# A change to a kernel

A Trainium2 kernel in raw Bass. Each change is traced through the code before it is run; then its result is given, and at the end why.

## The inputs

From the reference program:

~~~python
kernel_name = 'mk_gps_d1_gnn_r32_32dc75'
~~~

The reference program's inputs, by name, type and shape:

~~~text
x: float32 [96, 1024]
src: int32 [3072]
dst: int32 [3072]
edge_type_5: int32 [3072]
L0_gnn_edge_type_weights: float32 [4]
L0_gnn_wq: float32 [1024, 1024]
L0_gnn_bq: float32 [1024]
L0_gnn_wk: float32 [1024, 1024]
L0_gnn_bk: float32 [1024]
L0_gnn_wv: float32 [1024, 1024]
L0_gnn_bv: float32 [1024]
L0_gnn_wiq: float32 [1024, 1024]
L0_gnn_biq: float32 [1024]
L0_gnn_wik: float32 [1024, 1024]
L0_gnn_bik: float32 [1024]
L0_gnn_wiv: float32 [1024, 1024]
L0_gnn_biv: float32 [1024]
L0_gnn_wo: float32 [1024, 1024]
L0_gnn_bo: float32 [1024]
L0_mix_qkv_w: float32 [1024, 3072]
L0_mix_qkv_b: float32 [3072]
L0_mix_out_w: float32 [1024, 1024]
L0_mix_out_b: float32 [1024]
L0_mix_w1: float32 [1024, 128]
L0_mix_b1: float32 [128]
L0_mix_w2: float32 [128, 1024]
L0_mix_b2: float32 [1024]
L0_mix_g1: float32 [1024]
L0_mix_be1: float32 [1024]
L0_mix_g2: float32 [1024]
L0_mix_be2: float32 [1024]
L0_ffn_rhs: float32 [1024, 1024]
~~~

## The kernel

This version passes the check below. Parts that the changes do not touch are left out, as marked.

~~~python
from contextlib import ExitStack
import concourse.bass as bass
from concourse import mybir
F32 = mybir.dt.float32
BF16 = mybir.dt.bfloat16
I32 = mybir.dt.int32
ALU = mybir.AluOpType
ACT = mybir.ActivationFunctionType
AX = mybir.AxisListType
P = 128
N = 96
D = 1024
KT = D // P
H = 16
HD = D // H
E = 3072
EC = E // P
HALF = 512
TPB = KT // 2
LN_EPS = 1e-5
ATTN_EPS = 1e-6
ABSMAX_FLOOR = 1e-12
INT8_MAX = 127.0
ROUND = 1.5 * 2.0 ** 23
FAR = 1e30
DIGIT = 4
DIGIT0 = 80
ORDER = ["q", "mk", "mv", "mq", "k", "v", "q2", "ow", "k2", "v2", "w12", "wo"]
CHUNK = 2 * D
RING = 9
RHS_AFTER = 6
FIRST = {}
_n = 0
for _w in ORDER:
    FIRST[_w] = _n
    _n += 1 if _w == "w12" else 4
CHUNKS = _n
COLS = ["bq", "bk", "bv", "biq", "bik", "biv", "mqb", "mkb", "mvb", "outb", "g1", "be1", "g2", "be2"]
COL = {name: KT * i for i, name in enumerate(COLS)}
COL_B1 = KT * len(COLS)
NCOLS = COL_B1 + 1
def build(nc, x, weights, rhs, cols, rowbias, edge_cols, edge_rows, etw, out):
    assert CHUNKS % RING == 0
    with ExitStack() as ctx:
        sems = {}
        def ev(name):
            if name not in sems:
                sems[name] = ctx.enter_context(nc.semaphore(name))
            return sems[name]
        def sb(name, shape, dt=F32):
            return ctx.enter_context(nc.sbuf_tensor(name, shape, dt))
# ... lines 52 to 57 left out
        base_rows = sb("base_rows", [N, D])
# ... lines 59 to 73 left out
        cols_sb = sb("cols_sb", [P, NCOLS])
        rowb = sb("rowb", [2, D])
        hT = sb("hT", [P, N])
# ... lines 77 to 80 left out
        ones = sb("ones", [P, P])
# ... lines 82 to 85 left out
        edge_i = sb("edge_i", [P, 3, EC], I32)
# ... lines 87 to 93 left out
        etw_sb = sb("etw_sb", [N, 4])
# ... lines 95 to 100 left out
        ecode = sb("ecode", [N, N], I32)
        ecodef = sb("ecodef", [N, N])
        absent = sb("absent", [N, N])
        mask = sb("mask", [N, N])
        mtmp = sb("mtmp", [N, N])
        z_sb = sb("z_sb", [P, KT])
        stats = sb("stats", [N, 4, 2, 6])
        mv = sb("mv", [N, 4, 2])
        sd = sb("sd", [N, 4])
        rstd = sb("rstd", [N, 4])
        smax = sb("smax", [N, H])
        ssum = sb("ssum", [N, H])
        rsum = sb("rsum", [N, H])
        lscale = sb("lscale", [N, 4])
        ramax = sb("ramax", [P, 2, 256])
        rinv = sb("rinv", [P, 2, 256])
        rscale = sb("rscale", [P, D])
        q8T = sb("q8T", [P, KT, N], BF16)
        eps = sb("eps", [N, 1])
        warm = sb("warm", [N, 1])
        y1T, owT = xnT, expT
        q2T, k2T, aT = mqT, mkT, vT
# ... lines 123 to 125 left out
        x1_rows, xl_rows = xn_rows, ln_rows
        q_rows = mv_rows[:, 0:D // 2].bitcast(BF16)
        probsT = late[0:N, 0:H * N].rearrange("p (h n) -> p h n", h=H)
        v2_rows = late[0:N, H * N:H * N + D]
        keyrow = late[0:2, 0:E // 2].bitcast(BF16)
        src_hot = late[:, E // 2:E // 2 + EC * N // 2].bitcast(BF16).rearrange("p (c n) -> p c n", c=EC)
        edge_row_i = rhs_q[:, :, :].rearrange("p a b -> p (a b)")[0:2, 0:2 * E].bitcast(I32)
        bank = [ctx.enter_context(nc.psum_tensor(f"bank{i}", [P, HALF], F32)) for i in range(8)]
        def slot(w, q):
            return ring[:, (FIRST[w] + q) % RING, :]
        def chunk_count(w, q):
            return FIRST[w] + q + 1
        def tiles(b):
            return bank[b][:, 0:TPB * N].rearrange("p (j n) -> p j n", j=TPB)
        def col(name, j0, j1):
            return cols_sb[:, COL[name] + j0:COL[name] + j1]
        def spread(ap, n):
            return ap.unsqueeze(2).to_broadcast([ap.shape[0], ap.shape[1], n])
        def group_heads(g):
            return range(8 * (g // 2) + g % 2, 8 * (g // 2) + 8, 2)
        block = ctx.enter_context(nc.Block())
        @block.sync
        def _(sp):
            sp.dma_start(x_rows[:, :], x).then_inc(ev("x_loaded"), 16)
            sp.dma_start(rowb[:, :], rowbias).then_inc(ev("rowb_loaded"), 16)
            for s in range(RING):
                sp.dma_start(ring[:, s, :], weights[s]).then_inc(ev(f"slot_full{s}"), 16)
            with sp.Fori(1, CHUNKS // RING) as r:
                for s in range(RING):
                    sp.wait_ge(ev("chunk_done"), r * RING + (s + 1 - RING))
                    sp.dma_start(ring[:, s, :], weights[bass.ds(r * RING + s, 1)].rearrange("a p n -> (a p) n"))\
                        .then_inc(ev(f"slot_full{s}"), 16)
            for h in range(2):
                sp.wait_ge(ev("out_ready"), h + 1)
                sp.dma_start(out[:, h * HALF:(h + 1) * HALF], x1_rows[:, h * HALF:(h + 1) * HALF])\
                    .then_inc(ev("out_stored"), 16)
            sp.wait_ge(ev("out_stored"), 32)
        @block.gpsimd
        def _(pool):
            pool.memset(ident[:, :], 0.0).then_inc(ev("zeros"), 1)
            pool.memset(identb[:, :], 0.0).then_inc(ev("zeros"), 1)
            pool.memset(upper[:, :], 1.0).then_inc(ev("zeros"), 1)
            pool.wait_ge(ev("zeros"), 3)
            pool.affine_select(out=ident[:, :], in_=ident[:, :], compare_op=ALU.not_equal, fill=1.0, base=0,
                               pattern=[[-1, P]], channel_multiplier=1).then_inc(ev("ident"), 1)
            pool.affine_select(out=identb[:, :], in_=identb[:, :], compare_op=ALU.not_equal, fill=1.0, base=0,
                               pattern=[[-1, P]], channel_multiplier=1).then_inc(ev("identb"), 1)
            pool.affine_select(out=upper[:, :], in_=upper[:, :], compare_op=ALU.is_ge, fill=0.0, base=-1,
                               pattern=[[1, P]], channel_multiplier=-1).then_inc(ev("upper"), 1)
            pool.iota(node_iota[:, :], [[1, N]], base=0, channel_multiplier=0,
                      allow_small_or_imprecise_dtypes=True).then_inc(ev("node_iota"), 1)
            pool.iota(digit_exp[:, :], [[DIGIT, EC]], base=DIGIT0, channel_multiplier=0).then_inc(ev("digit_exp"), 1)
            pool.wait_ge(ev("edge_rows_loaded"), 16)
            pool.tensor_copy(keyrow, edge_row_i).then_inc(ev("keyrow"), 1)
            pool.wait_ge(ev("edge_cols_loaded"), 16)
            pool.tensor_copy(edge_f[:, :, :], edge_i[:, :, :]).then_inc(ev("edge_f"), 1)
            pool.wait_ge(ev("x_loaded"), 16)
            pool.wait_ge(ev("rowbias_out"), 2)
            pool.tensor_tensor(base_rows[:, :], x_rows[:, :], base_rows[:, :], ALU.add).then_inc(ev("base0"), 1)
            pool.wait_ge(ev("chunk_done"), RHS_AFTER)
            for c in range(2):
                pool.dma_start(rhs_stage[:, c, :], rhs[c]).then_inc(ev(f"rhs_full{c}"), 16)
            for c in range(4):
                pool.wait_ge(ev("rhs_pmax"), c + 1)
                pool.partition_all_reduce(ramax[:, c % 2, :], ramax[:, c % 2, :], P,
                                          bass.bass_isa.ReduceOp.max).then_inc(ev("rhs_amax"), 1)
                if c + 2 < 4:
                    pool.wait_ge(ev("rhs_rounded"), c + 1)
                    pool.dma_start(rhs_stage[:, c % 2, :], rhs[c + 2]).then_inc(ev(f"rhs_full{c % 2}"), 16)
            pool.wait_ge(ev("base0"), 1)
            pool.wait_ge(ev("y1_rows"), 2)
            pool.tensor_tensor(base_rows[:, :], base_rows[:, :], y1_rows[:, :], ALU.add).then_inc(ev("base"), 1)
        @block.scalar
        def _(act):
            A = nc.scalar
            act.dma_start(edge_row_i, edge_rows).then_inc(ev("edge_rows_loaded"), 16)
            act.dma_start(edge_i[:, :, :], edge_cols).then_inc(ev("edge_cols_loaded"), 16)
            act.dma_start(cols_sb[:, :], cols).then_inc(ev("cols_loaded"), 16)
            act.dma_start(etw_sb[:, :], etw).then_inc(ev("etw_loaded"), 16)
            def deviation(i):
                act.wait_ge(ev("ln_stats"), i + 1)
                A.activation(sd[:, i:i + 1], mv[:, i, 1:2], ACT.Sqrt, bias=eps[:, :]).then_inc(ev("ln_sd"), 1)
            def add_bias(banks, h, dst, bias, name):
                for j in range(TPB * h, TPB * h + TPB):
                    ins = A.activation(dst[:, j, :], tiles(banks[h])[:, j % TPB, :], ACT.Identity,
                                       bias=col(bias, j, j + 1))
                ins.then_inc(ev(name), 1)
            def drain_T(w, banks, dst, bias, name):
                for h in range(2):
                    act.wait_ge(ev("chunk_done"), chunk_count(w, 2 * h + 1))
                    add_bias(banks, h, dst, bias, name)
            def copy_rows(dst, banks, ready, name):
                for h in range(2):
                    act.wait_ge(ev(ready), h + 1)
                    A.activation(dst[:, h * HALF:(h + 1) * HALF], bank[banks[h]][0:N, :], ACT.Copy).then_inc(ev(name), 1)
            def round_rhs(c):
                act.wait_ge(ev("rhs_scaled"), c + 1)
                st = rhs_stage[:, c % 2, :]
                A.activation(st, st, ACT.Copy, bias=ROUND).then_inc(ev("rhs_magic"), 1)
                act.wait_ge(ev("rhs_magic"), c + 1)
                A.activation(rhs_q[:, c, :], st, ACT.Copy, bias=-ROUND).then_inc(ev("rhs_rounded"), 1)
            act.wait_ge(ev("eps_set"), 1)
            A.activation(warm[:, :], eps[:, :], ACT.Sqrt).then_inc(ev("warm"), 1)
            deviation(0)
            act.wait_ge(ev("xn_tr"), 2)
            A.activation(xnT[:, TPB:KT, :], tiles(1), ACT.Copy).then_inc(ev("xnT_b"), 1)
            deviation(1)
            copy_rows(base_rows, (6, 7), "rowbias_ps", "rowbias_out")
            act.wait_ge(ev("etw_loaded"), 16)
            A.activation(sp_a[:, :], etw_sb[:, :], ACT.Abs).then_inc(ev("etw_abs"), 1)
            act.wait_ge(ev("etw_abs"), 1)
            A.activation(sp_b[:, :], sp_a[:, :], ACT.Exp, scale=-1.0).then_inc(ev("etw_exp"), 1)
            act.wait_ge(ev("etw_exp"), 1)
            A.activation(sp_a[:, :], sp_b[:, :], ACT.Ln, bias=1.0).then_inc(ev("etw_ln"), 1)
            act.wait_ge(ev("cols_loaded"), 16)
            drain_T("q", (2, 3), qT, "bq", "qT")
            drain_T("mk", (0, 1), mkT, "mkb", "mkT")
            act.wait_ge(ev("mk_neg"), 1)
            A.activation(expT[:, :, :], negT[:, :, :], ACT.Exp).then_inc(ev("mk_exp"), 1)
            drain_T("mv", (2, 3), mvT, "mvb", "mvT")
            copy_rows(kf_rows, (4, 5), "kf_tr", "kf_rows")
            copy_rows(mv_rows, (6, 7), "mv_tr", "mv_rows")
            drain_T("mq", (0, 1), mqT, "mqb", "mqT")
            act.wait_ge(ev("mq_neg"), 1)
            A.activation(expT[:, :, :], negT[:, :, :], ACT.Exp).then_inc(ev("mq_exp"), 1)
            round_rhs(0)
# ... lines 252 to 261 left out
            for g in range(4):
                act.wait_ge(ev("scores_shifted"), g + 1)
                hs = group_heads(g)
                pg = probs[:, hs[0]:hs[-1] + 1:2, :]
                A.activation(pg, pg, ACT.Exp).then_inc(ev("probs_exp"), 1)
            act.wait_ge(ev("h_ps"), 1)
            A.activation(hT[:, :], bank[2][:, 0:N], ACT.Gelu, bias=cols_sb[:, COL_B1:COL_B1 + 1]).then_inc(ev("hT"), 1)
            act.wait_ge(ev("hT"), 1)
            A.activation(warm[:, :], eps[:, :], ACT.Sqrt).then_inc(ev("warm"), 1)
            act.wait_ge(ev("chunk_done"), chunk_count("v2", 3))
            for h in range(2):
                A.activation(v2_rows[:, h * HALF:(h + 1) * HALF], bank[h][0:N, :], ACT.Copy).then_inc(ev("v2_rows"), 1)
            for h in range(2):
                act.wait_ge(ev("pv_ps"), h + 1)
                add_bias((0, 1), h, aT, "biv", "aT")
            deviation(3)
            for h in range(2):
                cs = slice(h * HALF, (h + 1) * HALF)
                act.wait_ge(ev("lq_magic"), h + 1)
                A.activation(q_rows[:, cs], xl_rows[:, cs], ACT.Copy, bias=-ROUND).then_inc(ev("q_rows"), 1)
            act.wait_ge(ev("q8_tr"), 2)
            A.activation(q8T[:, TPB:KT, :], bank[5][:, 0:TPB * N // 2].bitcast(BF16)
                         .rearrange("p (j n) -> p j n", j=TPB), ACT.Copy).then_inc(ev("q8T_b"), 1)
        @block.vector
        def _(dve):
            V = nc.vector
            def norm_stats(i, h, src):
                V.bn_stats(stats[:, i, h, :], src[:, h * HALF:(h + 1) * HALF]).then_inc(ev("bn"), 1)
            def norm_mean(i):
                dve.wait_ge(ev("bn"), 2 * i + 2)
                V.bn_aggr(mv[:, i, :], stats[:, i, :, :]).then_inc(ev("ln_stats"), 1)
            def norm_rstd(i):
                dve.wait_ge(ev("ln_sd"), i + 1)
                V.reciprocal(rstd[:, i:i + 1], sd[:, i:i + 1]).then_inc(ev("ln_rstd"), 1)
                dve.wait_ge(ev("ln_rstd"), i + 1)
            def layer_norm(i, src, dst, ready, values):
                for h in range(2):
                    dve.wait_ge(ev(ready), values[h])
                    norm_stats(i, h, src)
                norm_mean(i)
                norm_rstd(i)
                V.tensor_scalar(dst, src, mv[:, i, 0:1], rstd[:, i:i + 1], ALU.subtract, ALU.mult)\
                    .then_inc(ev("ln_done"), 1)
            def affine_T(banks, dst, g, b, ps_ready, name):
                for h in range(2):
                    js = slice(TPB * h, TPB * (h + 1))
                    dve.wait_ge(ev(ps_ready), h + 1)
                    V.tensor_tensor(dst[:, js, :], tiles(banks[h]), spread(col(g, js.start, js.stop), N), ALU.mult)\
                        .then_inc(ev(name + "_g"), 1)
                    dve.wait_ge(ev(name + "_g"), h + 1)
                    V.tensor_tensor(dst[:, js, :], dst[:, js, :], spread(col(b, js.start, js.stop), N), ALU.add)\
                        .then_inc(ev(name), 1)
            def features(src, neg, exp, ready, name):
                dve.wait_ge(ev(ready), 2)
                V.tensor_scalar(neg[:, :, :], src[:, :, :], 0.0, None, ALU.min).then_inc(ev(name + "_neg"), 1)
                dve.wait_ge(ev(name + "_exp"), 1)
                V.scalar_tensor_tensor(src[:, :, :], src[:, :, :], 0.0, exp[:, :, :], ALU.max, ALU.add)\
                    .then_inc(ev(name + "_feat"), 1)
            V.memset(eps[:, :], LN_EPS).then_inc(ev("eps_set"), 1)
            V.memset(ones[:, :], 1.0).then_inc(ev("ones"), 1)
            V.memset(keyw[:, :], 1.0).then_inc(ev("keyw0"), 1)
            V.memset(blockm[:, :], 0.0).then_inc(ev("blockm0"), 1)
# ... lines 324 to 339 left out
            esrc, edst, etype = (edge_f[:, i, :] for i in range(3))
            V.scalar_tensor_tensor(keyc[:, :], esrc, float(P), edst, ALU.mult, ALU.add).then_inc(ev("keyc"), 1)
            V.tensor_scalar(is0[:, :], etype, 0.0, 4.0, ALU.is_equal, ALU.mult).then_inc(ev("is0"), 1)
            dve.wait_ge(ev("digit_exp"), 1)
            V.tensor_scalar(digit[:, :], digit_exp[:, :], 23, None, ALU.logical_shift_left).then_inc(ev("digit"), 1)
            dve.wait_ge(ev("is0"), 1)
            V.tensor_tensor(code[:, :], etype, is0[:, :], ALU.add).then_inc(ev("code"), 1)
            dve.wait_ge(ev("code"), 1)
            dve.wait_ge(ev("digit"), 1)
            V.tensor_tensor(code[:, :], code[:, :], digit[:, :].bitcast(F32), ALU.mult).then_inc(ev("code"), 1)
            dve.wait_ge(ev("cols_loaded"), 16)
            affine_T((4, 5), lnT, "g1", "be1", "lnx_tr", "lnT")
            dve.wait_ge(ev("node_iota"), 1)
# ... lines 353 to 366 left out
            dve.wait_ge(ev("dup"), EC)
            V.scalar_tensor_tensor(code[:, :], dup[:, :], 0.0, code[:, :], ALU.is_equal, ALU.mult).then_inc(ev("code"), 1)
            dve.wait_ge(ev("code"), 3)
            dve.wait_ge(ev("dst_hot"), 1)
            V.tensor_tensor(dst_val[:, :, :], dst_val[:, :, :], spread(code[:, :], N), ALU.mult).then_inc(ev("dst_val"), 1)
            dve.wait_ge(ev("etw_ln"), 1)
            V.scalar_tensor_tensor(wmask[:, :], etw_sb[:, :], 0.0, sp_a[:, :], ALU.max, ALU.add).then_inc(ev("wmask"), 1)
            features(mkT, negT, expT, "mkT", "mk")
            dve.wait_ge(ev("mk_feat"), 1)
            V.tensor_reduce(z_sb[:, :], mkT[:, :, :], AX.X, ALU.add).then_inc(ev("z_sb"), 1)
            dve.wait_ge(ev("edge_ps"), 1)
            V.tensor_copy(esum[:, :], bank[6][0:N, 0:N]).then_inc(ev("esum"), 1)
            dve.wait_ge(ev("ident"), 1)
            V.tensor_scalar(ediag[:, :], ident[0:N, 0:N], 4.0, None, ALU.mult).then_inc(ev("ediag"), 1)
            V.tensor_scalar(far[:, :], ident[0:N, 0:N], FAR, -FAR, ALU.mult, ALU.add).then_inc(ev("far"), 1)
            dve.wait_ge(ev("esum"), 1)
            V.tensor_scalar(ecode[:, :], esum[:, :].bitcast(I32), 22, 7, ALU.logical_shift_right, ALU.bitwise_and)\
                .then_inc(ev("ecode"), 1)
            V.tensor_scalar(absent[:, :], esum[:, :], 0.0, None, ALU.is_equal).then_inc(ev("absent"), 1)
            dve.wait_ge(ev("absent"), 1)
            dve.wait_ge(ev("far"), 1)
            V.tensor_tensor(mtmp[:, :], absent[:, :], ediag[:, :], ALU.mult).then_inc(ev("mtmp"), 1)
            V.tensor_tensor(absent[:, :], absent[:, :], far[:, :], ALU.mult).then_inc(ev("absent"), 1)
            dve.wait_ge(ev("mtmp"), 1)
            dve.wait_ge(ev("ecode"), 1)
            V.tensor_tensor(ecodef[:, :], ecode[:, :], mtmp[:, :], ALU.add).then_inc(ev("ecodef"), 1)
            dve.wait_ge(ev("ecodef"), 1)
            dve.wait_ge(ev("wmask"), 1)
            prev = absent
            for i, c in enumerate((0, 2, 3, 4)):
# ... lines 397 to 401 left out
                dve.wait_ge(ev("absent"), 2)
                V.tensor_tensor(mask[:, :], prev[:, :], mtmp[:, :], ALU.add).then_inc(ev("mask"), 1)
                prev = mask
            def max_rhs(c):
                dve.wait_ge(ev(f"rhs_full{c % 2}"), 16 * (c // 2 + 1))
                V.tensor_reduce(ramax[:, c % 2, :], rhs_stage[:, c % 2, :].rearrange("p (k n) -> p n k", k=KT),
                                AX.X, ALU.max, apply_absolute_value=True).then_inc(ev("rhs_pmax"), 1)
            def scale_rhs(c):
                st = rhs_stage[:, c % 2, :].rearrange("p (k n) -> p k n", k=KT)
# ... lines 411 to 414 left out
                dve.wait_ge(ev("rhs_scale"), c + 1)
                V.reciprocal(rinv[:, c % 2, :], sc).then_inc(ev("rhs_inv"), 1)
                dve.wait_ge(ev("rhs_inv"), c + 1)
                V.tensor_tensor(st, st, rinv[:, c % 2, :].unsqueeze(1).to_broadcast([P, KT, 256]), ALU.mult)\
                    .then_inc(ev("rhs_div"), 1)
                dve.wait_ge(ev("rhs_div"), c + 1)
                V.tensor_scalar(st, st, INT8_MAX, -INT8_MAX, ALU.min, ALU.max).then_inc(ev("rhs_scaled"), 1)
            max_rhs(0)
            max_rhs(1)
# ... lines 424 to 427 left out
            V.tensor_tensor(kvz[:, 1, :, :], blockm[:, :].unsqueeze(1).to_broadcast([P, KT, P]),
                            spread(z_sb[:, :], P), ALU.mult).then_inc(ev("kv"), 1)
            for h in range(2):
                dve.wait_ge(ev("kv_ps"), h + 1)
                V.tensor_tensor(kvz[:, 0, TPB * h:TPB * (h + 1), :], bank[4 + h][:, :].rearrange("p (j n) -> p j n", j=TPB),
                                blockm[:, :].unsqueeze(1).to_broadcast([P, TPB, P]), ALU.mult).then_inc(ev("kv"), 1)
            scale_rhs(1)
            for h in range(2):
                js = slice(TPB * h, TPB * (h + 1))
                dve.wait_ge(ev("den_ps"), h + 1)
                V.tensor_scalar(negT[:, js, :], tiles(6 + h), ATTN_EPS, None, ALU.max).then_inc(ev("den"), 1)
            dve.wait_ge(ev("den"), 2)
            V.reciprocal(negT[:, :, :], negT[:, :, :]).then_inc(ev("rden"), 1)
            dve.wait_ge(ev("rden"), 1)
            for h in range(2):
                js = slice(TPB * h, TPB * (h + 1))
                V.tensor_tensor(yT[:, js, :], tiles(4 + h), negT[:, js, :], ALU.mult).then_inc(ev("yT"), 1)
            for c in (2, 3):
                max_rhs(c)
                scale_rhs(c)
            for h in range(2):
                js = slice(TPB * h, TPB * (h + 1))
                dve.wait_ge(ev("owT"), h + 1)
                V.tensor_tensor(y1T[:, js, :], xnT[:, js, :], owT[:, js, :], ALU.add).then_inc(ev("y1T"), 1)
            layer_norm(2, y1_rows[:, :], ln2_rows[:, :], "y1_rows", (1, 2))
            affine_T((2, 3), ln2T, "g2", "be2", "ln2_tr", "ln2T")
            dve.wait_ge(ev("mask"), 4)
            def shift_scores(g):
                hs = group_heads(g)
                pg = probs[:, hs[0]:hs[-1] + 1:2, :]
                mx = smax[:, 4 * g:4 * g + 4]
                dve.wait_ge(ev("scores_ps"), g + 1)
                V.scalar_tensor_tensor(pg, tiles(4 + g)[0:N, :, :], float(HD) ** -0.5,
                                       mask[:, :].unsqueeze(1).to_broadcast([N, 4, N]), ALU.mult, ALU.add)\
                    .then_inc(ev("scores"), 1)
                dve.wait_ge(ev("scores"), g + 1)
                V.tensor_reduce(mx, pg, AX.X, ALU.max).then_inc(ev("smax"), 1)
                dve.wait_ge(ev("smax"), g + 1)
                V.tensor_tensor(pg, pg, spread(mx, N), ALU.subtract).then_inc(ev("scores_shifted"), 1)
            def normalise(g):
                hs = group_heads(g)
                pg = probs[:, hs[0]:hs[-1] + 1:2, :]
                sm = ssum[:, 4 * g:4 * g + 4]
                rs = rsum[:, 4 * g:4 * g + 4]
                dve.wait_ge(ev("probs_exp"), g + 1)
                V.tensor_reduce(sm, pg, AX.X, ALU.add).then_inc(ev("ssum"), 1)
                dve.wait_ge(ev("ssum"), g + 1)
                V.reciprocal(rs, sm).then_inc(ev("rsum"), 1)
                dve.wait_ge(ev("rsum"), g + 1)
                V.tensor_tensor(pg, pg, spread(rs, N), ALU.mult).then_inc(ev("probs"), 1)
            shift_scores(0)
            for g in range(1, 4):
                shift_scores(g)
                normalise(g - 1)
            normalise(3)
            for g in range(4):
                hs = group_heads(g)
                dve.wait_ge(ev("probs_tr"), g + 1)
                V.tensor_copy(probsT[:, hs[0]:hs[-1] + 1:2, :], tiles(4 + g)[0:N, :, :]).then_inc(ev("probsT"), 1)
            dve.wait_ge(ev("base"), 1)
            for h in range(2):
                cs = slice(h * HALF, (h + 1) * HALF)
                dve.wait_ge(ev("wo_ps"), h + 1)
                V.tensor_tensor(x1_rows[:, cs], bank[2 + h][0:N, :], base_rows[:, cs], ALU.add).then_inc(ev("x1"), 1)
                dve.wait_ge(ev("x1"), h + 1)
                norm_stats(3, h, x1_rows)
            norm_mean(3)
            dve.wait_ge(ev("ln_stats"), 4)
            V.tensor_scalar(xl_rows[:, :], x1_rows[:, :], mv[:, 3, 0:1], None, ALU.subtract).then_inc(ev("centred"), 1)
            norm_rstd(3)
            dve.wait_ge(ev("centred"), 1)
            amax, ls, linv, qs = (lscale[:, i:i + 1] for i in range(4))
            V.tensor_reduce(amax, xl_rows[:, :], AX.X, ALU.max, apply_absolute_value=True).then_inc(ev("lq"), 1)
            dve.wait_ge(ev("lq"), 1)
            V.tensor_scalar(amax, amax, rstd[:, 3:4], ABSMAX_FLOOR, ALU.mult, ALU.max).then_inc(ev("lq"), 1)
            dve.wait_ge(ev("lq"), 2)
            V.tensor_scalar(ls, amax, 1.0 / INT8_MAX, None, ALU.mult).then_inc(ev("lq"), 1)
            dve.wait_ge(ev("lq"), 3)
            V.reciprocal(linv, ls).then_inc(ev("lq"), 1)
            dve.wait_ge(ev("lq"), 4)
            V.tensor_tensor(qs, linv, rstd[:, 3:4], ALU.mult).then_inc(ev("lq"), 1)
            dve.wait_ge(ev("lq"), 5)
            for h in range(2):
                cs = slice(h * HALF, (h + 1) * HALF)
                V.tensor_scalar(xl_rows[:, cs], xl_rows[:, cs], qs, INT8_MAX, ALU.mult, ALU.min).then_inc(ev("lq"), 1)
            for h in range(2):
                cs = slice(h * HALF, (h + 1) * HALF)
                dve.wait_ge(ev("lq"), 6 + h)
                V.tensor_scalar(xl_rows[:, cs], xl_rows[:, cs], -INT8_MAX, ROUND, ALU.max, ALU.add)\
                    .then_inc(ev("lq_magic"), 1)
            dve.wait_ge(ev("q8_tr"), 1)
            V.tensor_copy(q8T[:, 0:TPB, :], bank[4][:, 0:TPB * N // 2].bitcast(BF16)
                          .rearrange("p (j n) -> p j n", j=TPB)).then_inc(ev("q8T_a"), 1)
            for h in range(2):
                cs = slice(h * HALF, (h + 1) * HALF)
                dve.wait_ge(ev("ffn_ps"), h + 1)
                V.scalar_tensor_tensor(xl_rows[:, cs], bank[6 + h][0:N, :], ls, rscale[0:N, cs], ALU.mult, ALU.mult)\
                    .then_inc(ev("ffn"), 1)
                dve.wait_ge(ev("ffn"), h + 1)
                V.tensor_tensor(x1_rows[:, cs], x1_rows[:, cs], xl_rows[:, cs], ALU.add).then_inc(ev("out_ready"), 1)
        @block.tensor
        def _(pe):
            T = nc.tensor
            def chunk_arrived(w, q):
                c = FIRST[w] + q
                pe.wait_ge(ev(f"slot_full{c % RING}"), 16 * (c // RING + 1))
            def project_T(w, src, banks, q):
                chunk_arrived(w, q)
                for j in (2 * q, 2 * q + 1):
                    for k in range(KT):
                        ins = T.matmul(tiles(banks[j // TPB])[:, j % TPB, :],
                                       slot(w, q)[:, ((j % 2) * KT + k) * P:((j % 2) * KT + k + 1) * P],
                                       src[:, k, :], start=(k == 0), stop=(k == KT - 1))
                ins.then_inc(ev("chunk_done"), 1)
            def rows_to_T(src, banks, name):
                for h in range(2):
                    for j in range(TPB * h, TPB * h + TPB):
                        ins = T.transpose(tiles(banks[h])[:, j % TPB, :], src[:, j * P:(j + 1) * P], ident[0:N, 0:N])
                    ins.then_inc(ev(name), 1)
            def T_to_rows(src, banks, name):
                for h in range(2):
                    for j in range(TPB * h, TPB * h + TPB):
                        ins = T.transpose(bank[banks[h]][0:N, (j % TPB) * P:(j % TPB + 1) * P], src[:, j, :], ident[:, :])
                    ins.then_inc(ev(name), 1)
            def keys(r):
                pe.wait_ge(ev("rowbias_out"), 2)
                if r:
                    pe.wait_ge(ev("dup"), 8 * r)
                for b in range(2):
                    o = (2 * r + b) * HALF
                    T.matmul(bank[6 + b][:, :], keyw[:, :], keyrow[:, o:o + HALF], start=True, stop=True)\
                        .then_inc(ev("keys_ps"), 1)
            pe.wait_ge(ev("rowb_loaded"), 16)
            pe.wait_ge(ev("ones"), 1)
            for h in range(2):
                T.matmul(bank[6 + h][0:N, :], ones[0:2, 0:N], rowb[:, h * HALF:(h + 1) * HALF], start=True, stop=True)\
                    .then_inc(ev("rowbias_ps"), 1)
            pe.wait_ge(ev("ident"), 1)
            pe.wait_ge(ev("ln_done"), 1)
            rows_to_T(xn_rows, (0, 1), "xn_tr")
            pe.wait_ge(ev("xnT_a"), 1)
            pe.wait_ge(ev("xnT_b"), 1)
            project_T("q", xnT, (2, 3), 0)
            pe.wait_ge(ev("ln_done"), 2)
            rows_to_T(ln_rows, (4, 5), "lnx_tr")
            project_T("q", xnT, (2, 3), 1)
            pe.wait_ge(ev("keyrow"), 1)
            pe.wait_ge(ev("keyw"), 1)
            keys(0)
# ... lines 577 to 641 left out
            for q in range(1, 4):
                project_T("k2", kT, (2, 3), q)
            def project_rows(w, src, banks, q, start):
                chunk_arrived(w, q)
                for k in (2 * q, 2 * q + 1):
                    for h in range(2):
                        ins = T.matmul(bank[banks[h]][0:N, :], src[:, k, :],
                                       slot(w, q)[:, (k % 2) * D + h * HALF:(k % 2) * D + (h + 1) * HALF],
                                       start=start and k == 0, stop=(k == KT - 1), skip_group_check=True)
                ins.then_inc(ev("chunk_done"), 1)
            pe.wait_ge(ev("owT"), 2)
            project_rows("v2", vT, (0, 1), 0, True)
# ... lines 654 to 672 left out
            def turn_probs(g):
                pe.wait_ge(ev("probs"), g + 1)
                for i, h in enumerate(group_heads(g)):
                    ins = T.transpose(tiles(4 + g)[0:N, i, :], probs[:, h, :], ident[0:N, 0:N])
                ins.then_inc(ev("probs_tr"), 1)
            for g in range(3):
                turn_probs(g)
            pe.wait_ge(ev("hT"), 1)
            for h in range(2):
                ins = T.matmul(bank[2 + h][0:N, :], hT[:, :], w2[:, h * HALF:(h + 1) * HALF], start=True, stop=False,
                               skip_group_check=True)
            ins.then_inc(ev("chunk_done"), 1)
            turn_probs(3)
            pe.wait_ge(ev("v2_rows"), 2)
            for h in range(H):
                if h % 8 == 0:
                    pe.wait_ge(ev("probsT"), 2 + 2 * (h // 8))
                r = slice(HD * (h % 2), HD * (h % 2) + HD)
                ins = T.matmul(tiles(h // 8)[r, (h % 8) // 2, :], v2_rows[:, h * HD:(h + 1) * HD], probsT[:, h, :],
                               start=True, stop=True)
                if h % 8 == 7:
                    ins.then_inc(ev("pv_ps"), 1)
            for q in range(3):
                pe.wait_ge(ev("aT"), 1 + q // 2)
                project_rows("wo", aT, (2, 3), q, False)
            chunk_arrived("wo", 3)
            for h in range(2):
                for k in (KT - 2, KT - 1):
                    ins = T.matmul(bank[2 + h][0:N, :], aT[:, k, :],
                                   slot("wo", 3)[:, (k % 2) * D + h * HALF:(k % 2) * D + (h + 1) * HALF],
                                   start=False, stop=(k == KT - 1), skip_group_check=True)
                ins.then_inc(ev("wo_ps"), 1)
            pe.wait_ge(ev("identb"), 1)
            for h in range(2):
                pe.wait_ge(ev("q_rows"), h + 1)
                for j in range(TPB * h, TPB * h + TPB):
                    ins = T.transpose(bank[4 + h][:, 0:TPB * N // 2].bitcast(BF16)[:, (j % TPB) * N:(j % TPB + 1) * N],
                                      q_rows[:, j * P:(j + 1) * P], identb[0:N, 0:N])
                ins.then_inc(ev("q8_tr"), 1)
            pe.wait_ge(ev("q8T_a"), 1)
            pe.wait_ge(ev("q8T_b"), 1)
            pe.wait_ge(ev("rhs_rounded"), 4)
            for c in range(4):
                for k in range(KT):
                    ins = T.matmul(bank[6 + c // 2][0:N, (c % 2) * 256:(c % 2) * 256 + 256], q8T[:, k, :],
                                   rhs_q[:, c, k * 256:(k + 1) * 256], start=(k == 0), stop=(k == KT - 1))
                if c % 2:
                    ins.then_inc(ev("ffn_ps"), 1)
def kernel(**inputs):
    import numpy as np
    from concourse import bacc
    from concourse.bass_utils import run_bass_kernel_spmd
    a = {k: np.ascontiguousarray(v) for k, v in inputs.items()}
    g, m = "L0_gnn_", "L0_mix_"
    def blocks_T(w):
        return w.reshape(KT, P, 4, 2, P).transpose(2, 1, 3, 0, 4).reshape(4, P, CHUNK)
    def blocks_rows(w):
        return w.reshape(4, 2, P, D).transpose(0, 2, 1, 3).reshape(4, P, CHUNK)
    qkv = a[m + "qkv_w"]
    parts = {
        "q": blocks_T(a[g + "wq"].T), "k": blocks_T(a[g + "wk"].T), "v": blocks_T(a[g + "wv"].T),
        "q2": blocks_T(a[g + "wiq"].T), "k2": blocks_T(a[g + "wik"].T), "v2": blocks_rows(a[g + "wiv"].T),
        "mq": blocks_T(qkv[:, 0:D]), "mk": blocks_T(qkv[:, D:2 * D]), "mv": blocks_T(qkv[:, 2 * D:3 * D]),
        "ow": blocks_T(a[m + "out_w"]), "wo": blocks_rows(a[g + "wo"].T),
        "w12": np.concatenate([a[m + "w1"].reshape(KT, P, P).transpose(1, 0, 2).reshape(P, D), a[m + "w2"]], axis=1)[None],
    }
    weights = np.ascontiguousarray(np.concatenate([parts[w] for w in ORDER]))
    vectors = {
        "bq": a[g + "bq"], "bk": a[g + "bk"], "bv": a[g + "bv"], "biq": a[g + "biq"], "bik": a[g + "bik"],
        "biv": a[g + "biv"], "mqb": a[m + "qkv_b"][0:D], "mkb": a[m + "qkv_b"][D:2 * D], "mvb": a[m + "qkv_b"][2 * D:],
        "outb": a[m + "out_b"], "g1": a[m + "g1"], "be1": a[m + "be1"], "g2": a[m + "g2"], "be2": a[m + "be2"],
    }
    arrays = {
        "x_in": a["x"],
        "weights": weights,
        "rhs": np.ascontiguousarray(a["L0_ffn_rhs"].reshape(KT, P, 4, 256).transpose(2, 1, 0, 3).reshape(4, P, CHUNK)),
        "cols": np.ascontiguousarray(np.concatenate([vectors[n].reshape(KT, P).T for n in COLS] + [a[m + "b1"][:, None]], axis=1)),
        "rowbias": np.ascontiguousarray(np.stack([a[g + "bo"], a[m + "b2"]])),
        "edge_cols": np.ascontiguousarray(np.stack([a[n].reshape(EC, P).T for n in ("src", "dst", "edge_type_5")], axis=1)),
        "edge_rows": np.ascontiguousarray(np.stack([a["src"], a["dst"]])),
        "etw": np.ascontiguousarray(np.broadcast_to(a[g + "edge_type_weights"], (N, 4))),
    }
    nc = bacc.Bacc("TRN2", target_bir_lowering=False, num_devices=1)
    aps = [nc.dram_tensor(n, v.shape, mybir.dt.from_np(v.dtype), kind="ExternalInput").ap() for n, v in arrays.items()]
    out = nc.dram_tensor("out_rows", (N, D), F32, kind="ExternalOutput").ap()
    build(nc, *aps, out)
    r = run_bass_kernel_spmd(nc, [arrays], core_ids=[0])
    return r.results[0]["out_rows"]
~~~

## The check

Each version is built for the chip and then run in the instruction-level simulator with its race detector on. The run must end, and the outputs must be finite and agree with the reference within bounds. A version can fail by a data race, a semaphore race, a deadlock, NaN or inf, wrong values, a read of memory that it has not written, or a refusal by the build. The simulator fills memory that was never written with NaN and refuses most reads of bytes that still belong to an earlier tile.

## Change 1, to the kernel above

~~~diff
--- before.py
+++ after.py
@@ -16,6 +16,7 @@
 E = 3072
 EC = E // P
 HALF = 512
+QUARTER = 256
 TPB = KT // 2
 LN_EPS = 1e-5
 ATTN_EPS = 1e-6
@@ -28,6 +29,8 @@
 ORDER = ["q", "mk", "mv", "mq", "k", "v", "q2", "ow", "k2", "v2", "w12", "wo"]
 CHUNK = 2 * D
 RING = 9
+HEAD_WARM = (7, 6, 4)
+TAIL_WARM = 20
 RHS_AFTER = 6
 FIRST = {}
 _n = 0
@@ -104,14 +107,16 @@
         mask = sb("mask", [N, N])
         mtmp = sb("mtmp", [N, N])
         z_sb = sb("z_sb", [P, KT])
-        stats = sb("stats", [N, 4, 2, 6])
+        stats = sb("stats", [N, 3, 2, 6])
+        stats_x1 = sb("stats_x1", [N, 4, 6])
         mv = sb("mv", [N, 4, 2])
+        extremes = sb("extremes", [N, 2, 4])
         sd = sb("sd", [N, 4])
         rstd = sb("rstd", [N, 4])
         smax = sb("smax", [N, H])
         ssum = sb("ssum", [N, H])
         rsum = sb("rsum", [N, H])
-        lscale = sb("lscale", [N, 4])
+        lscale = sb("lscale", [N, 7])
         ramax = sb("ramax", [P, 2, 256])
         rinv = sb("rinv", [P, 2, 256])
         rscale = sb("rscale", [P, D])
@@ -155,11 +160,11 @@
                     sp.wait_ge(ev("chunk_done"), r * RING + (s + 1 - RING))
                     sp.dma_start(ring[:, s, :], weights[bass.ds(r * RING + s, 1)].rearrange("a p n -> (a p) n"))\
                         .then_inc(ev(f"slot_full{s}"), 16)
-            for h in range(2):
-                sp.wait_ge(ev("out_ready"), h + 1)
-                sp.dma_start(out[:, h * HALF:(h + 1) * HALF], x1_rows[:, h * HALF:(h + 1) * HALF])\
-                    .then_inc(ev("out_stored"), 16)
-            sp.wait_ge(ev("out_stored"), 32)
+            for c in range(4):
+                cs = slice(c * QUARTER, (c + 1) * QUARTER)
+                sp.wait_ge(ev("out_ready"), c + 1)
+                sp.dma_start(out[:, cs], x1_rows[:, cs]).then_inc(ev("out_stored"), 16)
+            sp.wait_ge(ev("out_stored"), 64)
         @block.gpsimd
         def _(pool):
             pool.memset(ident[:, :], 0.0).then_inc(ev("zeros"), 1)
@@ -175,8 +180,6 @@
             pool.iota(node_iota[:, :], [[1, N]], base=0, channel_multiplier=0,
                       allow_small_or_imprecise_dtypes=True).then_inc(ev("node_iota"), 1)
             pool.iota(digit_exp[:, :], [[DIGIT, EC]], base=DIGIT0, channel_multiplier=0).then_inc(ev("digit_exp"), 1)
-            pool.wait_ge(ev("edge_rows_loaded"), 16)
-            pool.tensor_copy(keyrow, edge_row_i).then_inc(ev("keyrow"), 1)
             pool.wait_ge(ev("edge_cols_loaded"), 16)
             pool.tensor_copy(edge_f[:, :, :], edge_i[:, :, :]).then_inc(ev("edge_f"), 1)
             pool.wait_ge(ev("x_loaded"), 16)
@@ -198,10 +201,10 @@
         @block.scalar
         def _(act):
             A = nc.scalar
+            act.wait_ge(ev("eps_set"), 1)
+            A.activation(warm[:, :], eps[:, :], ACT.Sqrt).then_inc(ev("warm"), 1)
+            act.dma_start(edge_i[:, :, :], edge_cols).then_inc(ev("edge_cols_loaded"), 16)
             act.dma_start(edge_row_i, edge_rows).then_inc(ev("edge_rows_loaded"), 16)
-            act.dma_start(edge_i[:, :, :], edge_cols).then_inc(ev("edge_cols_loaded"), 16)
-            act.dma_start(cols_sb[:, :], cols).then_inc(ev("cols_loaded"), 16)
-            act.dma_start(etw_sb[:, :], etw).then_inc(ev("etw_loaded"), 16)
             def deviation(i):
                 act.wait_ge(ev("ln_stats"), i + 1)
                 A.activation(sd[:, i:i + 1], mv[:, i, 1:2], ACT.Sqrt, bias=eps[:, :]).then_inc(ev("ln_sd"), 1)
@@ -224,12 +227,14 @@
                 A.activation(st, st, ACT.Copy, bias=ROUND).then_inc(ev("rhs_magic"), 1)
                 act.wait_ge(ev("rhs_magic"), c + 1)
                 A.activation(rhs_q[:, c, :], st, ACT.Copy, bias=-ROUND).then_inc(ev("rhs_rounded"), 1)
-            act.wait_ge(ev("eps_set"), 1)
-            A.activation(warm[:, :], eps[:, :], ACT.Sqrt).then_inc(ev("warm"), 1)
             deviation(0)
+            act.dma_start(cols_sb[:, :], cols).then_inc(ev("cols_loaded"), 16)
             act.wait_ge(ev("xn_tr"), 2)
             A.activation(xnT[:, TPB:KT, :], tiles(1), ACT.Copy).then_inc(ev("xnT_b"), 1)
             deviation(1)
+            act.dma_start(etw_sb[:, :], etw).then_inc(ev("etw_loaded"), 16)
+            act.wait_ge(ev("edge_rows_loaded"), 16)
+            A.activation(keyrow, edge_row_i, ACT.Copy).then_inc(ev("keyrow"), 1)
             copy_rows(base_rows, (6, 7), "rowbias_ps", "rowbias_out")
             act.wait_ge(ev("etw_loaded"), 16)
             A.activation(sp_a[:, :], etw_sb[:, :], ACT.Abs).then_inc(ev("etw_abs"), 1)
@@ -275,10 +280,6 @@
                 act.wait_ge(ev("pv_ps"), h + 1)
                 add_bias((0, 1), h, aT, "biv", "aT")
             deviation(3)
-            for h in range(2):
-                cs = slice(h * HALF, (h + 1) * HALF)
-                act.wait_ge(ev("lq_magic"), h + 1)
-                A.activation(q_rows[:, cs], xl_rows[:, cs], ACT.Copy, bias=-ROUND).then_inc(ev("q_rows"), 1)
             act.wait_ge(ev("q8_tr"), 2)
             A.activation(q8T[:, TPB:KT, :], bank[5][:, 0:TPB * N // 2].bitcast(BF16)
                          .rearrange("p (j n) -> p j n", j=TPB), ACT.Copy).then_inc(ev("q8T_b"), 1)
@@ -485,45 +486,66 @@
                 dve.wait_ge(ev("probs_tr"), g + 1)
                 V.tensor_copy(probsT[:, hs[0]:hs[-1] + 1:2, :], tiles(4 + g)[0:N, :, :]).then_inc(ev("probsT"), 1)
             dve.wait_ge(ev("base"), 1)
+            mean = mv[:, 3, 0:1]
+            for c in range(4):
+                cs = slice(c * QUARTER, (c + 1) * QUARTER)
+                dve.wait_ge(ev("wo_ps"), c + 1)
+                V.tensor_tensor(x1_rows[:, cs], bank[2 + c // 2][0:N, (c % 2) * QUARTER:(c % 2 + 1) * QUARTER],
+                                base_rows[:, cs], ALU.add).then_inc(ev("x1"), 1)
+                dve.wait_ge(ev("x1"), c + 1)
+                V.bn_stats(stats_x1[:, c, :], x1_rows[:, cs]).then_inc(ev("bn_x1"), 1)
+                V.tensor_reduce(extremes[:, 0, c:c + 1], x1_rows[:, cs], AX.X, ALU.max).then_inc(ev("x1_max"), 1)
+                if c == 3:
+                    dve.wait_ge(ev("bn_x1"), 4)
+                    V.bn_aggr(mv[:, 3, :], stats_x1[:, :, :]).then_inc(ev("ln_stats"), 1)
+                V.tensor_reduce(extremes[:, 1, c:c + 1], x1_rows[:, cs], AX.X, ALU.min).then_inc(ev("x1_min"), 1)
+            top, bottom, amax, absmax, inv, qs, ls = (lscale[:, i:i + 1] for i in range(7))
+            dve.wait_ge(ev("x1_max"), 4)
+            V.tensor_reduce(top, extremes[:, 0, :], AX.X, ALU.max).then_inc(ev("x1_max"), 1)
+            dve.wait_ge(ev("x1_min"), 4)
+            V.tensor_reduce(bottom, extremes[:, 1, :], AX.X, ALU.min).then_inc(ev("x1_min"), 1)
+            dve.wait_ge(ev("x1_min"), 5)
+            dve.wait_ge(ev("ln_stats"), 4)
+            V.tensor_scalar(bottom, bottom, mean, -1.0, ALU.subtract, ALU.mult).then_inc(ev("x1_min"), 1)
+            dve.wait_ge(ev("x1_max"), 5)
+            dve.wait_ge(ev("x1_min"), 6)
+            V.scalar_tensor_tensor(amax, top, mean, bottom, ALU.subtract, ALU.max).then_inc(ev("lq"), 1)
+            dve.wait_ge(ev("ln_sd"), 4)
+            dve.wait_ge(ev("lq"), 1)
+            V.scalar_tensor_tensor(absmax, sd[:, 3:4], ABSMAX_FLOOR, amax, ALU.mult, ALU.max).then_inc(ev("lq"), 1)
+            dve.wait_ge(ev("lq"), 2)
+            V.reciprocal(inv, absmax).then_inc(ev("lq"), 1)
+            dve.wait_ge(ev("lq"), 3)
+            V.tensor_scalar(qs, inv, INT8_MAX, None, ALU.mult).then_inc(ev("lq"), 1)
+            dve.wait_ge(ev("lq"), 4)
             for h in range(2):
                 cs = slice(h * HALF, (h + 1) * HALF)
-                dve.wait_ge(ev("wo_ps"), h + 1)
-                V.tensor_tensor(x1_rows[:, cs], bank[2 + h][0:N, :], base_rows[:, cs], ALU.add).then_inc(ev("x1"), 1)
-                dve.wait_ge(ev("x1"), h + 1)
-                norm_stats(3, h, x1_rows)
-            norm_mean(3)
-            dve.wait_ge(ev("ln_stats"), 4)
-            V.tensor_scalar(xl_rows[:, :], x1_rows[:, :], mv[:, 3, 0:1], None, ALU.subtract).then_inc(ev("centred"), 1)
-            norm_rstd(3)
-            dve.wait_ge(ev("centred"), 1)
-            amax, ls, linv, qs = (lscale[:, i:i + 1] for i in range(4))
-            V.tensor_reduce(amax, xl_rows[:, :], AX.X, ALU.max, apply_absolute_value=True).then_inc(ev("lq"), 1)
-            dve.wait_ge(ev("lq"), 1)
-            V.tensor_scalar(amax, amax, rstd[:, 3:4], ABSMAX_FLOOR, ALU.mult, ALU.max).then_inc(ev("lq"), 1)
-            dve.wait_ge(ev("lq"), 2)
-            V.tensor_scalar(ls, amax, 1.0 / INT8_MAX, None, ALU.mult).then_inc(ev("lq"), 1)
-            dve.wait_ge(ev("lq"), 3)
-            V.reciprocal(linv, ls).then_inc(ev("lq"), 1)
-            dve.wait_ge(ev("lq"), 4)
-            V.tensor_tensor(qs, linv, rstd[:, 3:4], ALU.mult).then_inc(ev("lq"), 1)
-            dve.wait_ge(ev("lq"), 5)
+                V.tensor_scalar(xl_rows[:, cs], x1_rows[:, cs], mean, qs, ALU.subtract, ALU.mult).then_inc(ev("lq"), 1)
             for h in range(2):
                 cs = slice(h * HALF, (h + 1) * HALF)
-                V.tensor_scalar(xl_rows[:, cs], xl_rows[:, cs], qs, INT8_MAX, ALU.mult, ALU.min).then_inc(ev("lq"), 1)
+                dve.wait_ge(ev("lq"), 5 + h)
+                V.tensor_scalar(xl_rows[:, cs], xl_rows[:, cs], ROUND, ROUND + INT8_MAX, ALU.add, ALU.min)\
+                    .then_inc(ev("lq_magic"), 1)
             for h in range(2):
                 cs = slice(h * HALF, (h + 1) * HALF)
-                dve.wait_ge(ev("lq"), 6 + h)
-                V.tensor_scalar(xl_rows[:, cs], xl_rows[:, cs], -INT8_MAX, ROUND, ALU.max, ALU.add)\
-                    .then_inc(ev("lq_magic"), 1)
+                dve.wait_ge(ev("lq_magic"), h + 1)
+                V.tensor_scalar(q_rows[:, cs], xl_rows[:, cs], ROUND - INT8_MAX, -ROUND, ALU.max, ALU.add)\
+                    .then_inc(ev("q_rows"), 1)
             dve.wait_ge(ev("q8_tr"), 1)
             V.tensor_copy(q8T[:, 0:TPB, :], bank[4][:, 0:TPB * N // 2].bitcast(BF16)
                           .rearrange("p (j n) -> p j n", j=TPB)).then_inc(ev("q8T_a"), 1)
-            for h in range(2):
-                cs = slice(h * HALF, (h + 1) * HALF)
-                dve.wait_ge(ev("ffn_ps"), h + 1)
-                V.scalar_tensor_tensor(xl_rows[:, cs], bank[6 + h][0:N, :], ls, rscale[0:N, cs], ALU.mult, ALU.mult)\
-                    .then_inc(ev("ffn"), 1)
-                dve.wait_ge(ev("ffn"), h + 1)
+            V.reciprocal(rstd[:, 3:4], sd[:, 3:4]).then_inc(ev("ln_rstd"), 1)
+            dve.wait_ge(ev("ln_rstd"), 4)
+            V.tensor_scalar(ls, absmax, rstd[:, 3:4], 1.0 / INT8_MAX, ALU.mult, ALU.mult).then_inc(ev("ls"), 1)
+            dve.wait_ge(ev("ls"), 1)
+            V.tensor_scalar(xl_rows[:, :], rscale[0:N, :], ls, None, ALU.mult).then_inc(ev("scales"), 1)
+            dve.wait_ge(ev("scales"), 1)
+            for c in range(4):
+                cs = slice(c * QUARTER, (c + 1) * QUARTER)
+                dve.wait_ge(ev("ffn_ps"), c + 1)
+                V.tensor_tensor(xl_rows[:, cs], bank[6 + c // 2][0:N, (c % 2) * QUARTER:(c % 2 + 1) * QUARTER],
+                                xl_rows[:, cs], ALU.mult).then_inc(ev("ffn"), 1)
+                dve.wait_ge(ev("ffn"), c + 1)
                 V.tensor_tensor(x1_rows[:, cs], x1_rows[:, cs], xl_rows[:, cs], ALU.add).then_inc(ev("out_ready"), 1)
         @block.tensor
         def _(pe):
@@ -557,14 +579,20 @@
                     o = (2 * r + b) * HALF
                     T.matmul(bank[6 + b][:, :], keyw[:, :], keyrow[:, o:o + HALF], start=True, stop=True)\
                         .then_inc(ev("keys_ps"), 1)
+            def warm_up(n):
+                for _ in range(n):
+                    T.matmul(bank[5][:, 0:P], ones[:, :], ones[:, :], start=True, stop=True)
+            pe.wait_ge(ev("ones"), 1)
+            warm_up(HEAD_WARM[0])
             pe.wait_ge(ev("rowb_loaded"), 16)
-            pe.wait_ge(ev("ones"), 1)
             for h in range(2):
                 T.matmul(bank[6 + h][0:N, :], ones[0:2, 0:N], rowb[:, h * HALF:(h + 1) * HALF], start=True, stop=True)\
                     .then_inc(ev("rowbias_ps"), 1)
+            warm_up(HEAD_WARM[1])
             pe.wait_ge(ev("ident"), 1)
             pe.wait_ge(ev("ln_done"), 1)
             rows_to_T(xn_rows, (0, 1), "xn_tr")
+            warm_up(HEAD_WARM[2])
             pe.wait_ge(ev("xnT_a"), 1)
             pe.wait_ge(ev("xnT_b"), 1)
             project_T("q", xnT, (2, 3), 0)
@@ -692,16 +720,21 @@
                                start=True, stop=True)
                 if h % 8 == 7:
                     ins.then_inc(ev("pv_ps"), 1)
-            for q in range(3):
-                pe.wait_ge(ev("aT"), 1 + q // 2)
+            for q in range(2):
+                pe.wait_ge(ev("aT"), 1)
                 project_rows("wo", aT, (2, 3), q, False)
+            pe.wait_ge(ev("aT"), 2)
+            chunk_arrived("wo", 2)
             chunk_arrived("wo", 3)
-            for h in range(2):
-                for k in (KT - 2, KT - 1):
-                    ins = T.matmul(bank[2 + h][0:N, :], aT[:, k, :],
-                                   slot("wo", 3)[:, (k % 2) * D + h * HALF:(k % 2) * D + (h + 1) * HALF],
+            for c in range(4):
+                for k in range(TPB, KT):
+                    ins = T.matmul(bank[2 + c // 2][0:N, (c % 2) * QUARTER:(c % 2 + 1) * QUARTER], aT[:, k, :],
+                                   slot("wo", k // 2)[:, (k % 2) * D + c * QUARTER:(k % 2) * D + (c + 1) * QUARTER],
                                    start=False, stop=(k == KT - 1), skip_group_check=True)
                 ins.then_inc(ev("wo_ps"), 1)
+            pe.wait_ge(ev("rhs_rounded"), 4)
+            for _ in range(TAIL_WARM):
+                T.matmul(bank[0][:, :], rhs_q[:, 0, 0:P], rhs_q[:, 0, 0:HALF], start=True, stop=True)
             pe.wait_ge(ev("identb"), 1)
             for h in range(2):
                 pe.wait_ge(ev("q_rows"), h + 1)
@@ -709,14 +742,13 @@
                     ins = T.transpose(bank[4 + h][:, 0:TPB * N // 2].bitcast(BF16)[:, (j % TPB) * N:(j % TPB + 1) * N],
                                       q_rows[:, j * P:(j + 1) * P], identb[0:N, 0:N])
                 ins.then_inc(ev("q8_tr"), 1)
-            pe.wait_ge(ev("q8T_a"), 1)
-            pe.wait_ge(ev("q8T_b"), 1)
-            pe.wait_ge(ev("rhs_rounded"), 4)
-            for c in range(4):
-                for k in range(KT):
-                    ins = T.matmul(bank[6 + c // 2][0:N, (c % 2) * 256:(c % 2) * 256 + 256], q8T[:, k, :],
-                                   rhs_q[:, c, k * 256:(k + 1) * 256], start=(k == 0), stop=(k == KT - 1))
-                if c % 2:
+            for c, k0 in ((0, 0), (1, 0), (0, TPB), (1, TPB), (2, 0), (2, TPB), (3, 0), (3, TPB)):
+                pe.wait_ge(ev("q8T_b" if k0 else "q8T_a"), 1)
+                for k in range(k0, k0 + TPB):
+                    ins = T.matmul(bank[6 + c // 2][0:N, (c % 2) * QUARTER:(c % 2 + 1) * QUARTER], q8T[:, k, :],
+                                   rhs_q[:, c, k * QUARTER:(k + 1) * QUARTER], start=(k == 0), stop=(k == KT - 1),
+                                   skip_group_check=True)
+                if k0:
                     ins.then_inc(ev("ffn_ps"), 1)
 def kernel(**inputs):
     import numpy as np
~~~

### Trace

1. The diff in order.
- Constants: `QUARTER`, `HEAD_WARM`, `TAIL_WARM`.
- Buffers: `stats` becomes [N,3,2,6]; `stats_x1` [N,4,6] and `extremes` [N,2,4] are new; `lscale` gets 7 columns.
- sync: four stores on `out_ready` 1..4, final wait 64.
- gpsimd: the `keyrow` copy is removed.
- scalar: the warm activation moves first, loads are reordered, `keyrow` is made here, and the `q_rows` rounding is removed.
- vector: the x1 tail works in quarters on banks 2 and 3, with min/max statistics, a new rounding chain, and FFN quarters on banks 6 and 7.
- tensor: warm matmuls use banks 5 and 0. The second half of wo is per quarter, with `wo_ps` 1..4. FFN matmuls are reordered, with `ffn_ps` 1..4.

2. Does the smaller `stats` still cover its users? `layer_norm` is called with 2 in the printed tail, and `norm_stats(3, ...)` is gone. Index 3 now uses `stats_x1`, whose four writes are awaited by `bn_x1` 4 before `bn_aggr`. `mv[:, 3, :]` still exists. Space growth is about 100 bytes.

3. Stores: `out_ready` rises once per c in the last vector loop, to 4. Four DMAs add 64, which matches `wait_ge(ev("out_stored"), 64)`. Each store reads only its own quarter, and later adds write other quarters.

4. Could the moved loads deadlock? ACT first waits `eps_set`, vector's first instruction. `cols` is issued after `deviation(0)`, which needs `ln_stats` 1. Vector's printed `cols_loaded` wait comes just before the lnx affine. `etw` follows `deviation(1)`; the ACT wait comes later, and vector reaches `etw_sb` through `etw_ln`. The printed lines show no cycle; 324 to 339 are left out.

5. `keyrow` on ACT: `edge_row_i` is int32 [2,3072] in SBUF, and `keyrow` is bf16 [2,3072]. Node numbers under 96 are exact in bf16. ACT waits `edge_rows_loaded` 16, PE waits `keyrow` 1. The aliased `rhs_q` bytes are overwritten by `round_rhs(0)` only after long ACT waits on PE products. The users of `late` are not fully printed, but the vector copies into `probsT`, which reuse the bytes of `keyrow`, follow PE's key matmuls, which need `keyrow`.

6. Head warm-up: it reads `ones` after `ev("ones")` and writes `bank[5][:, 0:P]`. The first printed reader of bank 5 is the lnx affine, after PE's own later transposes overwrite it. MATMULs run in program order on PE, so the junk is gone.

7. Tail warm-up: bank 0 was read by ACT for aT, and PE has waited `aT` 2. `rhs_q` is complete at `rhs_rounded` 4. That chain does not depend on this point of PE, so the earlier wait adds no cycle in what is printed (`scale_rhs` is partly left out).

8. wo bookkeeping: FIRST["wo"] = 41. q = 0,1 raise `chunk_done`; the ring's last wait is 4*9 + 9 - 9 = 36, already passed. k = 4,5 use slot 2 and k = 6,7 use slot 3, both awaited by `chunk_arrived`. Banks 2 and 3 were opened by the w2 matmuls with start=True, and every wo matmul has start=False, so the sums are right.

9. Now access to bank 2 in time. For c=0, PE writes bank 2 columns 0..255 for k = 4..7, then `ins.then_inc(ev("wo_ps"), 1)` gives 1. With no wait, PE goes on to c=1, writing bank 2 columns 256..511, partitions 0..95. Vector passes `dve.wait_ge(ev("wo_ps"), c + 1)` at 1 and reads `bank[2 + c // 2][0:N, 0:256]`, the same bank and the same three quadrants. Does anything order that read with PE's c=1 writes? The `wo_ps` value 1 covers only c=0. PE's next waits are `rhs_rounded`, `identb` and `q_rows`, all after c=3. Nothing does. The columns are disjoint, but the Trainium skill's PSUM page states that a collision goes by bank and quadrant, not by address, and that a TensorE write against a VectorE read there raises an error and can give the reader wrong data. In the middle, c=1 finishes bank 2 and PE moves to bank 3, but the read for c=0 may still be running. At c=2 the same pairing recurs in bank 3 against c=3. The old code incremented `wo_ps` once per whole bank, so the removed form did not have the overlap.

10. x1 statistics: `top` is read after `x1_max` 5; `bottom` goes through `x1_min` 5, then 6. `amax` = max(top-mean, mean-bottom). `absmax` = max(sd*floor, amax), so `ls` = absmax*rstd/127 equals the old scale. Clamping at ROUND±127 is exact in fp32. `q_rows` waits `lq_magic` 1 and 2. Rewriting `xl_rows` by `scales` follows the wait on `ls` 1, which covers the vector's own earlier reads. This chain holds.

11. FFN order: (0,0), (1,0), (0,4), (1,4) all target bank 6. (0,0) with start=True at k=0 sets the bits of columns 0..255 and leaves the sum of k = 0..3. (1,0) has start=True at k=0 for columns 256..511. Does it touch the first group? The skill's PSUM page says that a first matmul clears the bits of the whole 2 KiB bank on its quadrants. Then (0,4), with start=False, finds clear bits and overwrites, so quarter 0 keeps only k = 4..7. Group 1's bits survive, so quarter 1 is right. Bank 7 runs (2,0),(2,4),(3,0),(3,4) in sequence and is right. `skip_group_check=True` keeps a group check from speaking. Output columns 0..255 lose half their contraction: finite, but wrong.

12. `ffn_ps` repeats step 9: it reaches 1 after (0,4), then (1,4) writes bank 6 while vector reads columns 0..255 of it. In bank 7, (3,0) follows `ffn_ps` 3 in the same way.

13. Two independent faults stand. The unordered PE write and vector read of bank 2 comes first, is repeated in banks 3, 6 and 7, and exists whatever the timing because no wait links the pair. The accumulation loss in bank 6 would show only in the final comparison. The forecast is a bank conflict at the wo quarters. Should disjoint columns in a bank be accepted, wrong values in output columns 0..255 would follow instead.

Verdict before the run: it fails with a data race (chance of passing: 5 in 100).

### Result

The version failed with a data race.

~~~text
PsumBankConflict: PSUM bank conflict (core 0): DVE READ(bank2) and the earlier PE WRITE(bank2) both use PSUM bank 2, partitions 0-31, and nothing orders them: the earlier instruction is PE instruction #787 and engine DVE is only synchronized with PE instructions through #783.
Prior Instruction I-1643 :  PE Matmult out=[dt.float32@bank2_set+256:[[512, 96], [1, 256]]] in=[dt.float32@ring_set+17664:[[18432, 128], [1, 256]], dt.float32@vT_set+672:[[768, 128], [1, 96]]] start_tensor_calc=False stop_tensor_calc=True tile_size=(128, 128) tile_position=(0, 0)  update:S[wo_ps]++1
Current Instruction I-684 : DVE TensorTensor wait:S[wo_ps]>=1 out=[dt.float32@xn_rows_set:[[1024, 96], [1, 256]]] in=[dt.float32@bank2_set:[[512, 96], [1, 256]], dt.float32@base_rows_set:[[1024, 96], [1, 256]]] op=AluOpType.add  update:S[x1]++1
~~~

## Trying a fix

Step 9 found it: the DVE read waits `wo_ps` >= 1, covering PE through #783, while #787 writes bank 2 at +256. Whole-bank waits supply the order; step 12 needs them for `ffn_ps`. Against step 11's loss bank 6's groups are made consecutive, so (2, 0) in bank 7 fills the gap.

~~~diff
--- before.py
+++ after.py
@@ -490,5 +490,5 @@
             for c in range(4):
                 cs = slice(c * QUARTER, (c + 1) * QUARTER)
-                dve.wait_ge(ev("wo_ps"), c + 1)
+                dve.wait_ge(ev("wo_ps"), 2 * (c // 2) + 2)
                 V.tensor_tensor(x1_rows[:, cs], bank[2 + c // 2][0:N, (c % 2) * QUARTER:(c % 2 + 1) * QUARTER],
                                 base_rows[:, cs], ALU.add).then_inc(ev("x1"), 1)
@@ -543,5 +543,5 @@
             for c in range(4):
                 cs = slice(c * QUARTER, (c + 1) * QUARTER)
-                dve.wait_ge(ev("ffn_ps"), c + 1)
+                dve.wait_ge(ev("ffn_ps"), 2 * (c // 2) + 2)
                 V.tensor_tensor(xl_rows[:, cs], bank[6 + c // 2][0:N, (c % 2) * QUARTER:(c % 2 + 1) * QUARTER],
                                 xl_rows[:, cs], ALU.mult).then_inc(ev("ffn"), 1)
@@ -743,5 +743,5 @@
                                       q_rows[:, j * P:(j + 1) * P], identb[0:N, 0:N])
                 ins.then_inc(ev("q8_tr"), 1)
-            for c, k0 in ((0, 0), (1, 0), (0, TPB), (1, TPB), (2, 0), (2, TPB), (3, 0), (3, TPB)):
+            for c, k0 in ((0, 0), (2, 0), (0, TPB), (1, 0), (1, TPB), (2, TPB), (3, 0), (3, TPB)):
                 pe.wait_ge(ev("q8T_b" if k0 else "q8T_a"), 1)
                 for k in range(k0, k0 + TPB):
~~~

Counts 2 and 4 end the PE writes of each bank before DVE reads it, and both counts are still reached. In the new order no bank has two open groups, and `ffn_ps` still rises in the order of c. The first half of quarter 2 needs only `q8T_a`. No space is added. The remaining risk is a hidden fault in the left-out lines, for instance over the moved loads or `keyrow`. Chance of passing: 86 in 100.

The patched version passed the check.

The pass bears out that the new `wo_ps` wait closes the reported conflict in bank 2; the new `ffn_ps` wait does the same for banks 6 and 7, which no run had reported. The patched version was not run on a chip. It cures the fault. It is the cure tried for step 11's loss that makes bank 6's groups run one after the other; the loss itself came from interleaving them. The new FFN order was not tested alone, so step 11's loss is not proven by a run. Given up is the overlap of vector's first quarter of a bank with PE's second: counts 1 and 3 of `wo_ps` and `ffn_ps` now release nothing. Stores stay in quarters.

## Why change 1 failed

The deciding rule, from the Trainium skill's PSUM page and the checker's message, is that order is needed per bank and quadrant, not per address. Before the change one `wo_ps` increment per half, and `if c % 2` for `ffn_ps`, released a bank only when PE had finished with it.

A chip can be harmed too, whenever the two accesses overlap in time. The page measures a TensorE write overlapping a VectorE read of one bank and quadrant as `PSUM_COLLISION`, status 1004, with wrong data read. This kernel on a chip: not run.

The trace in hindsight. Step 9 decided it: "PE's next waits are `rhs_rounded`, `identb` and `q_rows`, all after c=3".

The conflict in bank 3 follows from the same lines, and those in banks 6 and 7 from the `ffn_ps` lines of step 12, but they were not reported, since the run stopped at bank 2. The lost half-sum in step 11 was not reached either; by the PSUM page's zero-region rule it stands, and the patched version does not have it, since each bank's groups now run one after the other.

The first result settles that disjoint columns do not excuse the overlap. Steps 4, 5 and 7 rested partly on left-out lines; the patched version's pass bears them out in the simulator.

To carry over. When a PSUM result is handed over in smaller pieces, check every write that the producer still makes to the same bank and quadrants, at any address: it must be ordered before the read, by the count that the reader waits for, or after the read, by a wait of the producer. Where accumulation groups are interleaved in one bank, also check what each `start=True` clears.
